# A change to a kernel

A Trainium2 kernel in Tile. Each change is traced through the code before it is run; then its result is given, and at the end why.

## The inputs

From the reference program:

~~~python
kernel_name = 'mk_hybrid_d1_jaxref_r4_f88e99'
~~~

The reference program's inputs, by name, type and shape:

~~~text
L0_attn_a_x: float32 [8, 1024, 256]
L0_attn_a_ln_w: float32 [256]
L0_attn_a_ln_b: float32 [256]
L0_attn_a_Wq: float32 [256, 256]
L0_attn_a_Wk: float32 [256, 256]
L0_attn_a_Wv: float32 [256, 512]
L0_attn_a_Wg: float32 [256, 512]
L0_attn_a_g_norm_w: float32 [128]
L0_attn_a_Wo: float32 [512, 256]
L0_attn_b_wq: float32 [256, 256]
L0_attn_b_bq: float32 [256]
L0_attn_b_wk: float32 [256, 256]
L0_attn_b_bk: float32 [256]
L0_attn_b_wv: float32 [256, 256]
L0_attn_b_bv: float32 [256]
L0_attn_b_wo: float32 [256, 256]
L0_attn_b_bo: float32 [256]
L0_attn_b_rel_bias: float32 [32, 16]
L0_ffn_W_r: float32 [256, 256]
L0_ffn_W_k: float32 [256, 256]
L0_ffn_W_v: float32 [256, 256]
L0_ffn_mu_r: float32 [256]
L0_ffn_mu_k: float32 [256]
~~~

## The kernel

This version passes the check below. Parts that the changes do not touch are left out, as marked.

~~~python
# ... lines 1 to 5 stand in the diff
from concourse import mybir
from concourse._compat import with_exitstack
F32 = mybir.dt.float32
F32R = mybir.dt.float32r
BF16 = mybir.dt.bfloat16
AF = mybir.ActivationFunctionType
ALU = mybir.AluOpType
AX = mybir.AxisListType
PSUM = bass.MemoryType.PSUM
DRAM = bass.MemoryType.DRAM
P = 128
B, T, D = 8, 1024, 256
NT = T // P
ND = D // P
HALF = 512
EPS = 1e-5
RH, RDK, RDV = 4, 64, 128
AH, AHD = 16, 16
# ... lines 24 to 49 stand in the diff
    ("ident", P), ("cos", NT * 32), ("sin", NT * 32), ("dec", 2 * RH), ("gc", RH // 2),
):
    _C[_name] = (_at, _at + _n)
    _at += _n
NCONST = _at
def constants():
    f = np.float32
    c = np.zeros((P, NCONST), f)
    def put(name, a):
        c[:, _C[name][0] : _C[name][1]] = a.reshape(P, -1)
    put("ident", np.eye(P, dtype=f))
    i = np.arange(P)
    inv = f(1.0) / f(10000.0) ** (np.arange(0, RDK, 2, dtype=f) / f(RDK))
    freqs = (np.arange(T, dtype=f)[:, None] * inv[None, :]).astype(f).astype(np.float64)
    tok = lambda a: a.astype(f).reshape(NT, P, 32).transpose(1, 0, 2)
    put("cos", tok(np.cos(freqs)))
    put("sin", tok(np.sin(freqs)))
    gamma = 1.0 - 2.0 ** (-5.0 - np.arange(RH))
    dec = np.concatenate(
# ... lines 69 to 71 left out
    put("dec", dec.astype(f))
    gc = np.zeros((P, RH // 2), f)
    for pr in range(RH // 2):
        gc[:RDK, pr] = gamma[2 * pr] ** P
        gc[RDK:, pr] = gamma[2 * pr + 1] ** P
    put("gc", gc)
    stat = np.zeros((2, NSTAT, T), f)
# ... lines 79 to 93 stand in the diff
        np.log(np.maximum(n, 1).astype(f) / f(half)) / f(np.log(MAXDIST / half)) * f(NBUCK - half)
    ).astype(np.int32)
    bucket = np.maximum(np.where(n < half, n, np.minimum(large, NBUCK - 1)), 0)
    assert (bucket[n >= P] == NBUCK - 1).all()
# ... lines 98 to 104 stand in the diff
    for k in ("Wq", "Wk", "Wv", "Wg", "Wo"):
        out["a_" + k] = a["L0_attn_a_" + k]
    chan = lambda v: v.reshape(ND, P).T
    out["a_ln"] = np.stack([chan(a["L0_attn_a_ln_w"]), chan(a["L0_attn_a_ln_b"])], axis=1)
    out["a_gn"] = a["L0_attn_a_g_norm_w"].reshape(P, 1)
    for k in ("W_r", "W_k", "W_v"):
        out["f_" + k] = a["L0_ffn_" + k].T
    out["f_mu"] = np.stack([chan(a["L0_ffn_mu_r"]), chan(a["L0_ffn_mu_k"])], axis=1)
    for k in ("wq", "wk", "wv", "wo"):
        out["b_" + k] = a["L0_attn_b_" + k].T
    out["b_bqk"] = np.stack([chan(a["L0_attn_b_bq"]), chan(a["L0_attn_b_bk"])], axis=1)
    out["b_bv"] = chan(a["L0_attn_b_bv"])
    out["b_bo"] = a["L0_attn_b_bo"].reshape(1, D)
    out["b_rel"] = a["L0_attn_b_rel_bias"]
    out.update(constants())
    return {k: np.ascontiguousarray(v) for k, v in out.items()}
@with_exitstack
def layer_kernel(ctx: ExitStack, tc: tile.TileContext, ap: dict, out: bass.AP):
    nc = tc.nc
    x = ap["x"]
    nc.scalar.add_instruction(
        mybir.InstLoadActFuncSet(
            name=nc.get_next_instruction_name(), act_func_set_id=0, ins=[], outs=[],
            engine=mybir.EngineType.Activation,
        )
    )
    cpool = ctx.enter_context(tc.tile_pool(name="const", bufs=1))
    work = ctx.enter_context(tc.tile_pool(name="work", bufs=2))
    psum = ctx.enter_context(tc.tile_pool(name="psum", bufs=2, space=PSUM))
# ... lines 134 to 164 stand in the diff
        return cm[:, _C[name][0] : _C[name][1]]
    ident = part("ident")
    cos = part("cos").rearrange("p (n d) -> p n d", n=NT)
    sin = part("sin").rearrange("p (n d) -> p n d", n=NT)
    dec, gc = part("dec"), part("gc")
    ln = const([P, 2, ND], "ln")
    nc.scalar.dma_start(ln, ap["a_ln"])
    halves = lambda shape, name: [const(shape, f"{name}{i}", F32R) for i in range(2)]
# ... lines 173 to 179 stand in the diff
            nc.scalar.copy(w[0][:, c], t)
            nc.vector.tensor_tensor(w[1][:, c], t, w[0][:, c], ALU.subtract)
    split(wqk, ("a_Wq", "a_Wk"))
    wo_a = const([P, RH, D], "wo_a")
    gn = const([P, 1], "gn")
# ... lines 185 to 187 left out
    mhalf = const([P, NT], "mhalf")
    nc.vector.memset(mhalf, -0.5)
    pms = [const([P, NT, 2, 4], f"pm{i}") for i in range(2)]
    for t in pms:
        nc.vector.memset(t, -3.0e38)
    vst = [const([P, 2, AH, VW], f"vst{i}") for i in range(1)]
    for t in vst:
# ... lines 195 to 209 stand in the diff
    wo_b = const([P, ND, D], "wo_b")
    bqk = const([P, 2, ND], "bqk")
    bo = const([2, D], "bo", F32R)
    ones = const([2, P], "ones", F32R)
    def next_ones():
        split(wv_a, ("a_Wv",))
        split(wg_a, ("a_Wg",))
        nc.scalar.dma_start(wo_a, ap["a_Wo"].rearrange("(h p) n -> p h n", p=P))
        nc.scalar.dma_start(gn, ap["a_gn"])
    def scale_out():
# ... lines 220 to 232 stand in the diff
            nc.vector.scalar_tensor_tensor(w[1], t, by, w[0], ALU.mult, ALU.subtract)
# ... lines 234 to 298 stand in the diff
        y = small([P, n], name + "_y", 4)
        nc.gpsimd.tensor_tensor(y, a, mhalf[:, :n], ALU.pow)
        t = small([P, n], name + "_t", 1)
        nc.gpsimd.tensor_tensor(t, y, y, ALU.mult)
        nc.gpsimd.tensor_tensor(t, t, a, ALU.mult)
        nc.gpsimd.tensor_scalar(t, t, -0.5, 1.5, ALU.mult, ALU.add)
        nc.gpsimd.tensor_tensor(y, y, t, ALU.mult)
        return y
    def rstd(var, n, scale, eps, name):
        a = small([P, n], name + "_a", 1)
        nc.gpsimd.tensor_scalar(a, var, scale, eps, ALU.mult, ALU.add)
        return power(a, n, name)
    def moments(xc, name):
        st = small([P, 2, 6], name + "_st", 1)
        mv = small([P, 2, 2], name + "_mv", 4)
# ... lines 314 to 317 left out
        nc.gpsimd.tensor_scalar(less, less, -1.0, 0.0, ALU.mult, ALU.add)
# ... lines 319 to 322 left out
    def turned(src, ps):
        p4 = ps.rearrange("p (c n t) -> p c n t", c=ND, n=2)
        for i in range(2):
            for c in range(ND):
                turn(p4[:, c, i, :], src[:, i, c * P : (c + 1) * P])
        return ps.rearrange("p (c t) -> p c t", c=ND)
    def product(a, b, name):
        m = small([P, 2], name, 4)
        nc.gpsimd.tensor_tensor(m, a, b, ALU.mult)
        return m
    def normed(xc, mv, rs, name):
        z = small([P, 2, D], "z", 2)
# ... lines 335 to 340 left out
    def rows_in(ap2, c):
        return ap2[c * CT : (c + 1) * CT, :].rearrange("(n p) d -> p n d", p=P)
    xc = {}
    def retention(b):
        norms = {}
        def prepare(c):
            t = tile2k("xc", 4).rearrange("p (n d) -> p n d", n=2)
# ... lines 348 to 350 left out
            a = small([P, 4], "a_a", 1)
            nc.gpsimd.tensor_scalar(a[:, 2:4], mv[:, :, 1], 1.0 + EPS, EPS * EPS, ALU.mult, ALU.add)
            nc.gpsimd.tensor_scalar(a[:, 0:2], mv[:, :, 1], 1.0, EPS, ALU.mult, ALU.add)
            rs = power(a, 4, "a")
            rs1, rz = rs[:, 0:2], rs[:, 2:4]
            s1, m1 = small([P, 2], "a_s1", 4), product(mv[:, :, 0], rs1, "a_m1")
            nc.gpsimd.tensor_scalar(s1, rs1, 1.0, 1.0, ALU.mult, ALU.add)
            norms[c] = mv, rz, s1, m1
        def turn_chunk(c):
# ... lines 360 to 366 left out
            ps = turned(z, misc("ntp"))
# ... lines 368 to 378 left out
        def project(n, w, name):
            ps = misc(name)
# ... lines 381 to 384 left out
        def queries_keys(n):
            qps = project(n, wqk, "qps")
# ... lines 387 to 400 left out
        def values(n):
            vps = project(n, wv_a, "vps")
# ... lines 403 to 406 left out
        def gates(n):
            gps = project(n, wg_a, "gps")
# ... lines 409 to 412 left out
        def turn_gated(n):
            gtp = misc("gtp")
# ... lines 415 to 419 left out
        def output(n, gT):
            wps = misc("wps")
# ... lines 422 to 427 left out
        def turned_heads(n):
            ta = tas[n]
            tps = misc("tps").rearrange("p (k t) -> p k t", k=4)
            for k in range(4):
                turn(tps[:, k, :], ta[:, k * P : (k + 1) * P])
            qb = qblks[n % 2]
            for hh in range(2):
                r = slice(hh * RDK, (hh + 1) * RDK)
                nc.scalar.copy(qb[r, :, hh, :], tps[r, 0:2, :])
            kT = small([P, 2, P], "kT", 2)
            nc.scalar.copy(kT, tps[:, 2:4, :])
            return qb, kT
        def scores(qb, kT):
            aps = misc("aps")
            for pr in range(2):
                mm(aps[:, pr * 256 : (pr + 1) * 256], kT[:, pr, :],
                   qb[:, pr].rearrange("p h t -> p (h t)"))
            at = tile2k("at")
            nc.scalar.copy(at, aps)
            a3 = at.rearrange("p (h t) -> p h t", h=RH)
            nc.gpsimd.affine_select(
                out=a3, in_=a3, pattern=[[0, RH], [1, P]], compare_op=ALU.is_ge, fill=0.0,
                base=0, channel_multiplier=-1,
            )
            return at
        def attend(n, qb, at, S):
            vs, gs = vss[n], gss[n]
            ops = misc("ops")
            for h in range(RH):
                o = ops[:, h * RDV : (h + 1) * RDV]
                if S is not None:
                    mm(o, qb[:, h // 2, h % 2, :], S[:, h // 2, :], True, False)
                mm(o, at[:, h * P : (h + 1) * P], vs[:, h * RDV : (h + 1) * RDV], S is None, True)
            ss = small([P, RH], "ss")
            junk = small([P, RDV], "junk", 1)
            for h in range(RH):
                nc.scalar.activation(
                    junk, ops[:, h * RDV : (h + 1) * RDV], AF.Square, accum_out=ss[:, h : h + 1]
                )
            nc.vector.tensor_tensor(gs, gs, ops, ALU.mult)
            ra = small([P, RH], "ao_a", 1)
            nc.vector.scalar_tensor_tensor(
                ra, ss, 1.0 / RDV, dec[:, RH : 2 * RH], ALU.mult, ALU.add
# ... lines 471 to 473 left out
            swift(b == 0).tensor_tensor(g3, g3, rr.unsqueeze(2).to_broadcast([P, RH, RDV]), ALU.mult)
        def state(n, S):
            ta, vs = tas[n], vss[n]
            sps = misc("sps")[:, : RH // 2 * RDV].rearrange("p (r v) -> p r v", v=RDV)
            for pr in range(2):
                for hh in range(2):
                    h = 2 * pr + hh
                    mm(sps[hh * RDK : (hh + 1) * RDK, pr],
                       ta[:, 256 + h * RDK : 256 + (h + 1) * RDK], vs[:, h * RDV : (h + 1) * RDV])
            S2 = small([P, RH // 2, RDV], "S", 2)
            if S is None:
                nc.vector.tensor_copy(S2, sps)
            else:
                nc.vector.tensor_tensor(S2, S, sps, ALU.add)
            for pr in range(RH // 2):
                nc.scalar.activation(S2[:, pr], S2[:, pr], AF.Copy, scale=gc[:, pr : pr + 1])
# ... lines 490 to 562 stand in the diff
            nc.gpsimd.memset(zT[:, :, 0:1], 0.0)
        else:
            nc.gpsimd.tensor_copy(zT[:, :, 0:1], lasts[name, b, ch - 1])
        nc.scalar.copy(zT[:, :, 1 : CT + 1], ps)
        prev, cur = zT[:, :, 0:CT], zT[:, :, 1 : CT + 1]
        xk = work.tile([P, ND, CT], F32, tag="xk" + own, name="xk", bufs=1)
        xr = work.tile([P, ND, CT], F32, tag="xr" + own, name="xr", bufs=1)
        eng.tensor_tensor(xk, cur, prev, ALU.subtract)
        for i, t in ((0, xr), (1, xk)):
            for c in range(ND):
# ... lines 573 to 586 stand in the diff
                for c in range(ND):
                    mm(ps[:, i * D : (i + 1) * D], src[:, c, i * P : (i + 1) * P], w[:, c],
                       c == 0, c == ND - 1)
            return ps
# ... lines 591 to 606 stand in the diff
        d = stk[s][b % 2, p]
# ... lines 608 to 626 stand in the diff
                    for c in range(ND):
# ... lines 628 to 635 stand in the diff
                for blk in range(2):
# ... lines 637 to 649 stand in the diff
                    mm3(vps[:, i * D : (i + 1) * D], [t[:, c, i * P : (i + 1) * P] for t in hT],
                        [t[:, c] for t in wb["wv"]], c == 0, c == ND - 1)
            vs = vst[0]
            nc.scalar.copy(
                vs[:, :, :, 0:AHD], vps.rearrange("p (n h d) -> p n h d", n=2, d=AHD)
            )
            for i in range(2):
                nc.sync.dma_start(
# ... lines 658 to 672 stand in the diff
            t, bass.AP(tensor=ud.tensor, offset=ud.offset + 2 * j * NU,
                       ap=[[1, P], [NU, 2], [1, 2 * P]]),
        )
        return t
    def maxima(b, j):
# ... lines 678 to 732 stand in the diff
        hank = [near_bias(2 * g + i, "hk2", 3) for i in range(2)]
        alone = b == B - 1 and g == NG - 1
        for hf in (1, 0):
            def near_of(kt):
                return [qr for qr in (NT - 2 - kt, NT - 1 - kt) if qr >= 0 and qr // 4 == hf]
            kts = sorted(range(NT), key=lambda kt: (not near_of(kt), kt))
            far = sum(not near_of(kt) for kt in kts)
            kts = [kt for n in range(NT) for kt in (kts[n : n + 1] + kts[NT - far + n : NT - far + n + 1])]
# ... lines 741 to 786 stand in the diff
            ri = small([P, 4, 4], "ri")
            nc.vector.reciprocal(ri, t4[:, :, :, AHD])
            on = work.tile([P, 4, 4 * AHD], F32, tag="on", name="on", bufs=1)
            nc.vector.tensor_tensor(
                on.rearrange("p n (h d) -> p n h d", d=AHD),
                t4[:, :, :, 0:AHD], ri.unsqueeze(3).to_broadcast([P, 4, 4, AHD]), ALU.mult,
            )
# ... lines 794 to 800 stand in the diff
            done.add(("w", b))
# ... lines 802 to 817 stand in the diff
                for k in range(ND):
                    mm(bps[:, i * D : (i + 1) * D], oT[:, k, i * P : (i + 1) * P], wo_b[:, k],
# ... lines 820 to 826 stand in the diff
    def lane(make):
        for b in range(B):
# ... lines 829 to 909 stand in the diff
        for k, v in arrays.items()
# ... lines 911 to 916 stand in the diff
~~~

## The check

Each version is built for the chip and then run in the instruction-level simulator with its race detector on. The run must end, and the outputs must be finite and agree with the reference within bounds. A version can fail by a data race, a semaphore race, a deadlock, NaN or inf, wrong values, a read of memory that it has not written, or a refusal by the build. The simulator fills memory that was never written with NaN and refuses most reads of bytes that still belong to an earlier tile. Tile gives a tile its slot at its first write; tiles of one tag take their slots in the order in which the code first writes them, while other ready work may be reordered; a deadlock over slots is found when the kernel is built.

## Change 1, to the kernel above

~~~diff
--- before.py
+++ after.py
@@ -1,5 +1,4 @@
 from contextlib import ExitStack
-import ml_dtypes
 import numpy as np
 import concourse.bass as bass
 import concourse.tile as tile
@@ -24,26 +23,31 @@
 NG = 4
 NPAIR = AH // 2
 NBUCK, MAXDIST = 32, 128
-Q_PARTS, K_PARTS = (0, 0, 1, 1, 0, 2), (0, 1, 0, 1, 2, 0)
+Q_PARTS, K_PARTS = (0, 0, 1), (0, 1, 0)
+NPART = 2
+HROWS = 64
 N_STEP = NT - 2
 NC, CT = 4, 2 * P
 VW = AHD + 1
-LEAD = 2
-NP1, NS2, NM = 2, 3, 2
-NH = 10
-BESIDE, PACE = 7.7, 32
-SUB = 2
-LP, LQ = 3.0, 6.0
-LF = 12.0
-EXTRA = 8
-LASTB, LASTG = 10.0, 5
+NJ = 5
+NE = 5
+LEAD = 40
+OTHERS = 1330.0
+START = 20.0
+SHARE = 1.08
 LATER = 1
-START = 100.0
-ROW_SHIFT = 6 * AHD
+RETAIN = 1.2
+ROW_SHIFT = 3 * AHD
 ROW_STEP = ROW_SHIFT + 2
-NSTAT = P - ROW_SHIFT
-assert ROW_STEP + 3 * N_STEP <= P
+NSTAT = HROWS - ROW_SHIFT
+assert ROW_STEP + NPART * N_STEP <= HROWS
 NU = 3 * P - 1
+HOLD = {
+    "s": 2.2, "p": 2.4, "qps": 3.6, "vps": 3.2, "gps": 3.4, "gtp": 1.6, "wps": 1.8, "tps": 2.2,
+    "aps": 2.0, "ops": 4.2, "sps": 1.4, "ntp": 2.6, "ftp": 1.6, "kps": 2.0, "rps": 2.0, "yps": 2.1,
+    "btp": 2.3, "qkp": 3.0, "bvp": 2.6, "obt": 1.6, "bop": 2.0, "otp": 1.8, "mxp": 1.2,
+    "ups": 1.5, "bps": 1.5,
+}
 _C = {}
 _at = 0
 for _name, _n in (
@@ -79,15 +83,15 @@
     blk = np.arange(T) // P
     stat[1, 0:2] = 1.0
     for s in range(N_STEP):
-        for part in range(3):
-            r = 2 + 3 * s + part
+        for part in range(NPART):
+            r = 2 + NPART * s + part
             stat[0, r] = (blk >= s + 2)[::-1]
             stat[1, r] = blk == s
-    far = np.zeros((NSTAT, 4), f)
-    far[0:2, 3] = 1.0
+    far = np.zeros((NSTAT, NPART + 1), f)
+    far[0:2, NPART] = 1.0
     for s in range(N_STEP):
-        for part in range(3):
-            far[2 + 3 * s + part, part] = 1.0
+        for part in range(NPART):
+            far[2 + NPART * s + part, part] = 1.0
     n = (NU - 1 - np.arange(NU)) - (P - 1)
     half = NBUCK // 2
     large = half + (
@@ -98,7 +102,7 @@
     hot = np.zeros((NBUCK, NU), f)
     hot[bucket, np.arange(NU)] += 1.0
     hot[0] -= 1.0
-    return {"c_main": c, "c_stat": stat.astype(ml_dtypes.bfloat16), "c_far": far, "c_hot": hot}
+    return {"c_main": c, "c_stat": stat, "c_far": far, "c_hot": hot}
 def laid_out(inp):
     a = {k: np.asarray(v) for k, v in inp.items()}
     out = {"x": a["L0_attn_a_x"]}
@@ -134,31 +138,43 @@
     dram = ctx.enter_context(tc.tile_pool(name="dram", bufs=1, space=DRAM))
     def const(shape, name, dt=F32):
         return cpool.tile(shape, dt, tag=name, name=name)
-    def bank(tag, name, bufs):
-        return psum.tile([P, HALF], F32, tag=tag, name=name, bufs=bufs)
+    def tile2k(tag, bufs=1, dt=F32):
+        return work.tile([P, HALF], dt, tag=tag, name=tag, bufs=bufs)
+    banks = psum.tile([P, 7, HALF], F32, tag="banks", name="banks", bufs=1)
+    until = [0.0] * 7
+    clock = [0.0]
+    def lend(name, n):
+        best = None
+        for b in range(7) if n == 1 else (0, 2, 4):
+            at = max(clock[0], *until[b : b + n]) if n == 2 else max(clock[0], until[b])
+            mate = 0.0 if n == 2 or b == 6 else max(0.0, 0.5 - 0.1 * max(0.0, until[b ^ 1] - at))
+            if best is None or (at + mate, at) < best[:2]:
+                best = (at + mate, at, b)
+        _, at, b = best
+        clock[0] = at
+        until[b : b + n] = [at + HOLD[name]] * n
+        return b
+    def room(n):
+        if n == 1:
+            return min(until)
+        return min(max(until[b], until[b + 1]) for b in (0, 2, 4))
     def misc(name):
-        return bank("m", name, NM)
-    order = mybir.DependencyInfo(mybir.DependencyClass.NoSync, mybir.DependencyReason.DATA)
-    queue = {"lane": None}
-    marks = []
-    def on_pe(ins):
-        lane = queue["lane"]
-        if lane is not None:
-            if queue.get(lane) is not None:
-                tc.add_manual_dep(ins.ins if hasattr(ins, "ins") else ins, queue[lane], order, reason="lane")
-            if len(marks) > PACE:
-                tc.add_manual_dep(ins.ins if hasattr(ins, "ins") else ins, marks[-1 - PACE], order, reason="pace")
-            queue[lane] = (ins.ins if hasattr(ins, "ins") else ins).name
-        else:
-            queue["main"] = (ins.ins if hasattr(ins, "ins") else ins).name
-        return ins
-    def mm(o, lhsT, rhs, start=True, stop=True):
-        on_pe(nc.tensor.matmul(o, lhsT, rhs, start=start, stop=stop))
+        return banks[:, lend(name, 1), :]
+    def pair(name):
+        b = lend(name, 2)
+        return banks[:, b : b + 2, :]
+    def mm(o, lhsT, rhs, start=True, stop=True, share=1.0):
+        nc.tensor.matmul(o, lhsT, rhs, start=start, stop=stop)
+        n = 1
+        for d in rhs.shape[1:]:
+            n *= d
+        clock[0] += share * (0.005 + (4 if rhs.dtype == F32 else 1) * max(n, 64) / 2400.0)
     def mm3(o, lhsT, rhs, first, last):
         for n, (i, j) in enumerate(((1, 0), (0, 1), (0, 0))):
             mm(o, lhsT[i], rhs[j], first and n == 0, last and n == 2)
     def turn(o, i):
-        on_pe(nc.tensor.transpose(o, i, ident))
+        nc.tensor.transpose(o, i, ident)
+        clock[0] += 0.11
     cm = const([P, NCONST], "cm")
     nc.scalar.dma_start(cm, ap["c_main"])
     def part(name):
@@ -173,7 +189,7 @@
     wqk, wv_a, wg_a = (halves([P, ND, 2 * D], n) for n in ("wqk", "wv_a", "wg_a"))
     def split(w, names):
         for c in range(ND):
-            t = work.tile([P, HALF], F32, tag="e", name="wt", bufs=4)
+            t = tile2k(f"xo{c % 2}", 2)
             for s, k in enumerate(names):
                 n = 2 * D // len(names)
                 nc.scalar.dma_start(t[:, s * n : (s + 1) * n], ap[k][c * P : (c + 1) * P])
@@ -195,15 +211,13 @@
         nc.gpsimd.memset(t[:, :, :, AHD:VW], 1.0)
     acc = psum.tile([P, HALF], F32, tag="acc", name="acc", bufs=1)
     nc.vector.memset(acc, 0.0)
-    stk = [dram.tile([2, P // AHD, AH, AHD, T], BF16, name=f"stk{i}", tag=f"stk{i}") for i in range(2)]
+    stk = [dram.tile([2, HROWS // AHD, AH, AHD, T], F32, name=f"stk{i}", tag=f"stk{i}") for i in range(2)]
     vd = [dram.tile([NG, NT, P, 4 * VW], F32, name=f"vd{i}", tag=f"vd{i}") for i in range(2)]
     xd = [dram.tile([T, D], F32, name=f"xd{i}", tag=f"xd{i}") for i in range(B)]
     od = [dram.tile([NT, P, D], F32, name=f"od{i}", tag=f"od{i}") for i in range(B)]
     ud = dram.tile([AH, NU], F32, name="ud", tag="ud")
     def small(shape, name, bufs=2, dt=F32):
         return work.tile(shape, dt, tag=name, name=name, bufs=bufs)
-    def tile2k(tag, bufs=1, dt=F32):
-        return work.tile([P, HALF], dt, tag=tag, name=tag, bufs=bufs)
     mu = const([P, 2, ND], "mu")
     wf = {k: const([P, ND, D], k) for k in ("W_r", "W_k", "W_v")}
     wb = {k: halves([P, ND, D], "b" + k) for k in ("wq", "wk", "wv")}
@@ -220,13 +234,13 @@
         nc.vector.tensor_scalar(wo_a, wo_a, gn, 0.5, ALU.mult, ALU.mult)
     def later():
         while ("q", 0, LATER) not in done:
-            yield 0
+            yield None
         nc.sync.dma_start(mu, ap["f_mu"])
         for k, t in wf.items():
             nc.sync.dma_start(t, ap["f_" + k].rearrange("(c p) n -> p c n", p=P))
         nc.vector.tensor_scalar(wf["W_v"], wf["W_v"], 0.5, None, ALU.mult)
         for k, w in wb.items():
-            t = work.tile([P, ND, D], F32, tag="e", name="wt", bufs=4)
+            t = tile2k("xo0", 2).rearrange("p (c n) -> p c n", c=ND)
             nc.sync.dma_start(t, ap["b_" + k].rearrange("(c p) n -> p c n", p=P))
             by = AHD**-0.5 if k == "wq" else 1.0
             nc.scalar.activation(w[0], t, AF.Copy, scale=by)
@@ -234,65 +248,65 @@
         nc.sync.dma_start(wo_b, ap["b_wo"].rearrange("(c p) n -> p c n", p=P))
         nc.sync.dma_start(bqk, ap["b_bqk"])
         nc.vector.tensor_scalar(bqk[:, 0, :], bqk[:, 0, :], AHD**-0.5, None, ALU.mult)
-        yield 0.1
+        yield 3.0
         rel = small([NBUCK, AH], "rel", 1)
         nc.sync.dma_start(rel, ap["b_rel"])
-        hot = tile2k("e", 4)
+        hot = tile2k("xo1", 2)
         nc.sync.dma_start(hot[:NBUCK, :NU], ap["c_hot"])
         ups = misc("ups")
         mm(ups[:AH, :NU], rel, hot[:NBUCK, :NU])
-        usb = tile2k("e", 4)
+        usb = tile2k("xo1", 2)
         nc.vector.tensor_copy(usb[:AH, :NU], ups[:AH, :NU])
         nc.sync.dma_start(ud, usb[:AH, :NU])
-        yield 2
-        bv, bo1 = small([P, ND], "bv", 1), tile2k("e", 4)[0:1, :D]
+        yield 3.0
+        bv, bo1 = small([P, ND], "bv", 1), tile2k("ob0")[0:1, :D]
         nc.sync.dma_start(bv, ap["b_bv"])
         nc.sync.dma_start(bo1, ap["b_bo"])
         bps = misc("bps")
         for c in range(ND):
             mm(bps[0:1, :D], bv[:, c : c + 1], wo_b[:, c], c == 0, c == ND - 1)
         nc.vector.tensor_tensor(bo1, bo1, bps[0:1, :D], ALU.add)
-        bos = [tile2k("e", 4, F32R)[0:1, :D] for _ in range(2)]
-        one = tile2k("e", 4)[0:2, :P]
+        bos = [tile2k("xo1", 2, F32R)[0:1, :D] for _ in range(2)]
+        one = tile2k("ob1")[0:2, :P]
         nc.vector.memset(one, 1.0)
         nc.vector.tensor_copy(ones, one)
         nc.vector.tensor_copy(bos[0], bo1)
         nc.vector.tensor_tensor(bos[1], bo1, bos[0], ALU.subtract)
-        both = tile2k("e", 4)[0:2, :D]
+        both = tile2k("xo0", 2)[0:2, :D]
         for i in range(2):
             nc.sync.dma_start(both[i : i + 1], bos[i].bitcast(F32))
         nc.vector.tensor_copy(bo, both)
-        yield 4
+        yield 1.0
         c_stat = ap["c_stat"]
         for i in range(2):
-            for r in range(ROW_SHIFT, P, AHD):
-                nc.sync.dma_start(
-                    stk[0][i, r // AHD],
-                    bass.AP(tensor=c_stat.tensor, offset=c_stat.offset + (r - ROW_SHIFT) * T,
-                            ap=[[0, AH], [T, AHD], [1, T]]),
-                )
-        stat = work.tile([P, T], BF16, tag="k", name="stat", bufs=NH)
+            nc.sync.dma_start(
+                stk[0][i, ROW_SHIFT // AHD],
+                bass.AP(tensor=c_stat.tensor, offset=c_stat.offset, ap=[[0, AH], [T, AHD], [1, T]]),
+            )
+        stat = work.tile([P, T], F32, tag="k", name="stat", bufs=NJ)
         nc.sync.dma_start(stat[:NSTAT], c_stat[1])
-        far = small([NSTAT, 4], "far", 1)
+        far = small([NSTAT, NPART + 1], "far", 1)
         nc.sync.dma_start(far, ap["c_far"])
         d31, d0 = small([NSTAT, AH], "d31", 1), small([NSTAT, AH], "d0", 1)
         nc.sync.dma_start(d31, ap["b_rel"][NBUCK - 1].partition_broadcast(NSTAT))
         nc.sync.dma_start(d0, ap["b_rel"][0].partition_broadcast(NSTAT))
         nc.vector.tensor_tensor(d31, d31, d0, ALU.subtract)
         fac = small([NSTAT, AH], "fac", 1)
-        nc.vector.tensor_scalar(fac, d31, 0.0, far[:, 3:4], ALU.mult, ALU.add)
-        for part in range(3):
-            db = small([NSTAT, AH], f"db{part}", 1, BF16)
+        nc.vector.tensor_scalar(fac, d31, 0.0, far[:, NPART : NPART + 1], ALU.mult, ALU.add)
+        for part in range(NPART):
+            db = small([NSTAT, AH], f"db{part}", 1, F32R)
             nc.vector.tensor_copy(db, d31)
-            nc.vector.tensor_tensor(d31, d31, db, ALU.subtract)
-            nc.vector.scalar_tensor_tensor(fac, db, far[:, part : part + 1], fac, ALU.mult, ALU.add)
+            nc.vector.tensor_tensor(d31, d31, db.bitcast(F32), ALU.subtract)
+            nc.vector.scalar_tensor_tensor(
+                fac, db.bitcast(F32), far[:, part : part + 1], fac, ALU.mult, ALU.add
+            )
         for h in range(AH):
-            kr = work.tile([P, T], BF16, tag="k", name="kr", bufs=NH)[:NSTAT]
+            kr = work.tile([P, T], F32, tag="k", name="kr", bufs=NJ)[:NSTAT]
             nc.vector.tensor_scalar(kr, stat[:NSTAT], fac[:, h : h + 1], None, ALU.mult)
             for i in range(2):
-                nc.sync.dma_start(stk[1][i, ROW_SHIFT // AHD :, h], kr)
+                nc.sync.dma_start(stk[1][i, ROW_SHIFT // AHD, h], kr)
             if h % 4 == 3:
-                yield 0.1
+                yield 0.0
     def swift(alone):
         return nc.vector if alone else nc.gpsimd
     def power(a, n, name):
@@ -490,73 +504,73 @@
             return S2
         S, gT = None, None
         while len(xc) >= 4:
-            yield 0
+            yield None
         prepare(0)
-        yield 0.1
+        yield 7.0
         nTs[0] = turn_chunk(0)
-        yield 2
+        yield RETAIN
         queries_keys(0)
         if b == 0:
             next_ones()
-        yield 6
+        yield RETAIN
         values(0)
         while len(xc) >= 4:
-            yield 0
+            yield None
         prepare(1)
-        yield 6
+        yield RETAIN
         qb, kT = turned_heads(0)
-        yield 2
+        yield RETAIN
         gates(0)
         if b == 0:
             scale_out()
-        yield 6
+        yield RETAIN
         at = scores(qb, kT)
-        yield 4
+        yield RETAIN
         for n in range(NT):
             more = n + 1 < NT
             if more:
                 queries_keys(n + 1)
                 done.add(("q", b, n + 1))
-                yield 6
+                yield RETAIN
             if n > 0:
                 gT = turn_gated(n - 1)
-                yield 2
+                yield RETAIN
             if more:
                 values(n + 1)
-                yield 6
+                yield RETAIN
             attend(n, qb, at, S)
-            yield 8
+            yield RETAIN
             if more:
                 S = state(n, S)
-                yield 4
+                yield RETAIN
             if n > 0:
                 output(n - 1, gT)
-                yield 8
+                yield RETAIN
             if more:
                 qb, kT = turned_heads(n + 1)
-                yield 2
+                yield RETAIN
                 gates(n + 1)
-                yield 6
+                yield RETAIN
                 if n % 2 == 0 and n + 2 < NT:
                     nTs[n // 2 + 1] = turn_chunk(n // 2 + 1)
                     if n // 2 + 2 < NC:
                         while len(xc) >= 4:
-                            yield 0
+                            yield None
                         prepare(n // 2 + 2)
-                    yield 2
+                    yield RETAIN
                 at = scores(qb, kT)
-                yield 4
+                yield RETAIN
         gT = turn_gated(NT - 1)
-        yield 2
+        yield RETAIN
         output(NT - 1, gT)
-        yield 8
+        yield RETAIN
     lasts = {}
     def ffn_chunk(xt, b, ch, name, own):
         eng = swift(name == "f" and b == 0 or name == "g" and b == B - 1)
         mv, rs = stats(xt, name)
-        yield 0.1
+        yield 7.0
         while ch > 0 and (name, b, ch - 1) not in lasts:
-            yield 0
+            yield None
         ps = turned(normed(xt, mv, rs, name), misc("ftp"))
         zT = work.tile([P, ND, CT + 1], F32, tag="zT" + own, name="zT", bufs=1)
         if ch == 0:
@@ -573,14 +587,14 @@
                 nc.vector.scalar_tensor_tensor(t[:, c], xk[:, c], mu[:, i, c : c + 1], prev[:, c], ALU.mult, ALU.add)
         lasts[name, b, ch] = small([P, ND, 1], name + "_last")
         nc.gpsimd.tensor_copy(lasts[name, b, ch], zT[:, :, CT : CT + 1])
-        yield 2
+        yield 5.0
         kps = misc("kps").rearrange("p (d t) -> p d t", d=ND)
         for d in range(ND):
             for c in range(ND):
                 mm(kps[:, d], wf["W_k"][:, c, d * P : (d + 1) * P], xk[:, c], c == 0, c == ND - 1)
         nc.scalar.activation(xk, kps, AF.Relu)
         eng.tensor_tensor(xk, xk, xk, ALU.mult)
-        yield 8
+        yield 0.8
         def to_tokens(src, w, name):
             ps = misc(name)
             for i in range(2):
@@ -591,16 +605,16 @@
         rps = to_tokens(xr, wf["W_r"], "rps")
         er = xr.rearrange("p c t -> p (c t)")
         nc.scalar.activation(er, rps, AF.Tanh, scale=0.5)
-        yield 8
+        yield 1.8
         yps = to_tokens(xk, wf["W_v"], "yps")
         nc.vector.scalar_tensor_tensor(er, er, 1.0, yps, ALU.add, ALU.mult)
         xf = xt.rearrange("p n d -> p (n d)")
         eng.tensor_tensor(xf, xf, er, ALU.add)
-        yield 8
+        yield 2.5
     def ffn_front(b):
         for c in range(NC):
             while ("r", b, c) not in done:
-                yield 0
+                yield None
             yield from ffn_chunk(xc[b, c], b, c, "f", "f")
             done.add(("f", b, c))
     def rows_of(s, b, t0, p):
@@ -608,19 +622,19 @@
         return bass.AP(tensor=d.tensor, offset=d.offset + t0, ap=[[T, P], [P * T, 2], [1, CT]])
     def project_b(b):
         while b >= 2 and (("w", b - 2) not in done or ("p", b - 2) not in done):
-            yield 0
+            yield None
         for ch in range(NC):
             while ("f", b, ch) not in done:
-                yield 0
+                yield None
             mv, rs = stats(xc[b, ch], "b")
-            yield 0.1
+            yield 7.0
             xt = xc.pop((b, ch))
             ps = turned(normed(xt, mv, rs, "b"), misc("btp"))
             nc.sync.dma_start(rows_in(xd[b], ch), xt)
             hT = [work.tile([P, ND, CT], F32R, tag=f"hT{i}", name="hT", bufs=1) for i in range(2)]
             nc.scalar.copy(hT[0], ps)
             nc.vector.tensor_tensor(hT[1], ps, hT[0], ALU.subtract)
-            yield 2
+            yield 2.2
             for s, w in ((0, "wq"), (1, "wk")):
                 ps = misc("qkp").rearrange("p (k t) -> p k t", k=2)
                 for blk in range(2):
@@ -628,8 +642,8 @@
                         mm3(ps[:, blk], [t[:, c, blk * P : (blk + 1) * P] for t in wb[w]],
                             [t[:, c] for t in hT], c == 0, c == ND - 1)
                 pt = [
-                    work.tile([P, 2, CT], BF16, tag=f"qk{i}", name=f"qk{i}", bufs=2)
-                    for i in range(3)
+                    work.tile([P, 2, CT], F32R, tag=f"qk{i}", name=f"qk{i}", bufs=2)
+                    for i in range(NPART)
                 ]
                 res = work.tile([P, 2, CT], F32, tag="res", name="res", bufs=1)
                 step = slice(None, None, -1) if s == 0 else slice(None)
@@ -637,13 +651,11 @@
                     bias = bqk[:, s, blk : blk + 1]
                     nc.scalar.activation(res[:, blk, step], ps[:, blk], AF.Identity, bias=bias)
                 nc.scalar.copy(pt[0], res)
-                swift(b == 0).tensor_tensor(res, res, pt[0], ALU.subtract)
-                swift(b == 0).tensor_scalar(pt[1], res, 1.0, 0.0, ALU.mult, ALU.add)
-                swift(b == 0).tensor_tensor(pt[2], res, pt[1], ALU.subtract)
+                swift(b == 0).tensor_tensor(pt[1], res, pt[0], ALU.subtract)
                 t0 = (NC - 1 - ch if s == 0 else ch) * CT
                 for p, i in enumerate((Q_PARTS, K_PARTS)[s]):
-                    nc.sync.dma_start(rows_of(s, b, t0, p), pt[i])
-                yield 6
+                    nc.sync.dma_start(rows_of(s, b, t0, p), pt[i].bitcast(F32))
+                yield 0.3
             vps = misc("bvp")
             for i in range(2):
                 for c in range(ND):
@@ -658,15 +670,23 @@
                     vd[b % 2][:, 2 * ch + i].rearrange("g p w -> p g w"),
                     vs[:, i].rearrange("p (g h) d -> p g (h d)", g=NG),
                 )
-            yield 6
+            yield 0.3
         done.add(("j", b))
     stacks = {}
-    def load_head(b, h):
-        q = work.tile([P, T], BF16, tag="q", name="q", bufs=NH)
-        k = work.tile([P, T], BF16, tag="k", name="k", bufs=NH)
-        for s, t in ((0, q), (1, k)):
-            nc.sync.dma_start(t, stk[s][b % 2, :, h])
-        stacks[b, h] = (q, k)
+    def load_pair(b, j):
+        q = work.tile([P, T], F32R, tag="q", name="q", bufs=NJ)
+        k = work.tile([P, T], F32R, tag="k", name="k", bufs=NJ)
+        for hh in range(2):
+            for s, t in ((1, k), (0, q)):
+                nc.sync.dma_start(
+                    t[hh * HROWS : (hh + 1) * HROWS, :].bitcast(F32), stk[s][b % 2, :, 2 * j + hh]
+                )
+        stacks[b, j] = (q, k)
+    def two(ps, q, k, qc, kc, queries):
+        for hh in range(2):
+            r = slice(hh * HROWS, (hh + 1) * HROWS)
+            a, m = (k[r, kc], q[r, qc]) if not queries else (q[r, qc], k[r, kc])
+            mm(ps[:, hh, :], a, m, share=0.5)
     def near_bias(j, tag, bufs):
         t = work.tile([P, 2, 2 * P], F32, tag=tag, name=tag, bufs=bufs)
         nc.sync.dma_start(
@@ -678,55 +698,56 @@
         pm = pms[j % 2]
         hank = near_bias(j, "hk1", 2)
         junk = work.tile([P, 2 * P], BF16, tag="jmax", name="jmax", bufs=1)
+        q, k = stacks[b, j]
         for qr in range(NT):
             qb = NT - 1 - qr
             for hf in range(2):
-                for hh in range(2):
-                    q, k = stacks[b, 2 * j + hh]
-                    t = bank("p1", "p1", NP1)
-                    mm(t, q[:, qr * P : (qr + 1) * P], k[:, hf * HALF : (hf + 1) * HALF])
-                    near = [kb for kb in (qb - 1, qb) if kb >= 0 and kb // 4 == hf]
-                    base = 2 * hf
-                    if near:
-                        c0, c1 = (near[0] % 4) * P, (near[-1] % 4 + 1) * P
-                        h0 = (near[0] - qb + 1) * P
+                t = pair("p")
+                two(t, q, k, slice(qr * P, (qr + 1) * P), slice(hf * HALF, (hf + 1) * HALF), True)
+                near = [kb for kb in (qb - 1, qb) if kb >= 0 and kb // 4 == hf]
+                base = 2 * hf
+                rest = t
+                if near:
+                    c0, c1 = (near[0] % 4) * P, (near[-1] % 4 + 1) * P
+                    h0 = (near[0] - qb + 1) * P
+                    for hh in range(2):
                         nc.vector.tensor_tensor_reduce(
-                            out=junk[:, : c1 - c0], in0=t[:, c0:c1],
+                            out=junk[:, : c1 - c0], in0=t[:, hh, c0:c1],
                             in1=hank[:, hh, h0 : h0 + c1 - c0],
                             scale=1.0, scalar=-3.0e38, op0=ALU.add, op1=ALU.max,
                             accum_out=pm[:, qr, hh, base : base + 1],
                         )
-                        if c0 == 0:
-                            rest = t[:, c1:]
-                        elif c1 == HALF:
-                            rest = t[:, :c0]
-                        else:
-                            rest = t.rearrange("p (a w) -> p a w", w=P)[:, 0:4:3, :]
-                        nc.vector.tensor_reduce(
-                            pm[:, qr, hh, base + 1 : base + 2], rest,
-                            AX.X if len(rest.shape) == 2 else AX.XY, ALU.max,
-                        )
+                    base += 1
+                    if c0 == 0:
+                        rest = t[:, :, c1:]
+                    elif c1 == HALF:
+                        rest = t[:, :, :c0]
                     else:
-                        nc.vector.tensor_reduce(pm[:, qr, hh, base : base + 1], t, AX.X, ALU.max)
-                    yield
+                        rest = t.rearrange("p h (a w) -> p h a w", w=P)[:, :, 0:4:3, :]
+                nc.vector.tensor_reduce(
+                    pm[:, qr, :, base], rest, AX.X if len(rest.shape) == 3 else AX.XY, ALU.max
+                )
+                yield
+    def shift(b, j):
+        pm = pms[j % 2]
         mx = small([P, 2, NT], "mx")
         nc.vector.tensor_reduce(
             mx.rearrange("p h n -> p n h"), pm, AX.X, ALU.max, negate=True
         )
-        ps = bank("p1", "mxp", NP1)
-        on_pe(nc.tensor.transpose(ps[: 2 * NT, :P], mx.rearrange("p h n -> p (h n)"), ident))
-        mr = small([2 * NT, 2, P], "mr", 2, BF16)
+        ps = misc("mxp")
+        turn(ps[: 2 * NT, :P], mx.rearrange("p h n -> p (h n)"))
+        mr = small([2 * NT, 2, P], "mr", 2, F32R)
         nc.scalar.copy(mr[:, 0, :], ps[: 2 * NT, :P])
         nc.vector.tensor_tensor(mr[:, 1, :], ps[: 2 * NT, :P], mr[:, 0, :], ALU.subtract)
-        md = dram.tile([2, NT, 2, P], BF16, name="md", tag="md", bufs=3)
-        nc.sync.dma_start(md.rearrange("h n s t -> (h n) s t"), mr)
+        md = dram.tile([2, NT, 2, P], F32, name="md", tag="md", bufs=3)
+        nc.sync.dma_start(md.rearrange("h n s t -> (h n) s t"), mr.bitcast(F32))
+        q, _ = stacks[b, j]
         for hh in range(2):
-            q, _ = stacks[b, 2 * j + hh]
+            r = hh * HROWS + ROW_SHIFT
             nc.sync.dma_start(
-                q[ROW_SHIFT : ROW_SHIFT + 2, :].rearrange("s (n t) -> s n t", n=NT),
+                q[r : r + 2, :].bitcast(F32).rearrange("s (n t) -> s n t", n=NT),
                 md[hh].rearrange("n s t -> s n t"),
             )
-        yield
     def weigh(b, g):
         va = work.tile([P, NT, 4 * VW], F32, tag="va", name="va", bufs=2)
         nc.sync.dma_start(va, vd[b % 2][g].rearrange("n p w -> p n w"))
@@ -741,46 +762,52 @@
             kts = list(dict.fromkeys(kts))
             turns = [kts, [kts[n ^ 1] for n in range(NT)]]
             def values(n, es):
-                for j, e in enumerate(es):
-                    kt = turns[j % 2][n]
-                    mm(acc[32 * j : 32 * j + VW, :], va[:, kt, j * VW : (j + 1) * VW], e,
-                       n == 0, n == NT - 1)
+                for j in range(4):
+                    kt = turns[j // 2][n]
+                    mm(acc[32 * j : 32 * j + VW, :], va[:, kt, j * VW : (j + 1) * VW],
+                       es[j // 2][:, j % 2, :], n == 0, n == NT - 1, share=0.28)
             last = None
             for n in range(NT):
                 es = []
-                for jj in range(4):
-                    kt = turns[jj % 2][n]
+                for pr in range(2):
+                    kt = turns[pr][n]
                     near = near_of(kt)
-                    q, k = stacks[b, 4 * g + jj]
-                    ps = bank("s2", "s2", NS2)
-                    mm(ps, k[:, kt * P : (kt + 1) * P], q[:, hf * HALF : (hf + 1) * HALF])
-                    e = work.tile([P, HALF], F32, tag="e", name="e", bufs=4)
+                    q, k = stacks[b, 2 * g + pr]
+                    ps = pair("s")
+                    two(ps, q, k, slice(hf * HALF, (hf + 1) * HALF), slice(kt * P, (kt + 1) * P), False)
+                    e = work.tile([P, 2, HALF], F32, tag="e2", name="e2", bufs=NE)
                     if near:
                         c0, c1 = (near[0] % 4) * P, (near[-1] % 4 + 1) * P
                         h0 = (near[0] - (NT - 2 - kt)) * P
-                        u = hank[jj // 2][:, jj % 2, h0 : h0 + c1 - c0]
+                        u = hank[pr][:, :, h0 : h0 + c1 - c0]
+                        part = e[:, :, c0:c1]
                         if alone:
-                            nc.vector.tensor_tensor(e[:, c0:c1], ps[:, c0:c1], u, ALU.add)
+                            nc.vector.tensor_tensor(part, ps[:, :, c0:c1], u, ALU.add)
                         else:
-                            nc.scalar.copy(e[:, c0:c1], ps[:, c0:c1])
-                            nc.gpsimd.tensor_tensor(e[:, c0:c1], e[:, c0:c1], u, ALU.add)
-                        for a0, a1 in ((0, c0), (c1, HALF)):
-                            if a1 > a0:
-                                nc.scalar.activation(e[:, a0:a1], ps[:, a0:a1], AF.Exp)
-                        nc.scalar.activation(e[:, c0:c1], e[:, c0:c1], AF.Exp)
+                            nc.scalar.copy(part, ps[:, :, c0:c1])
+                            nc.gpsimd.tensor_tensor(part, part, u, ALU.add)
+                        if c0 == P and c1 == 3 * P:
+                            cut4 = lambda t: t.rearrange("p h (a w) -> p h a w", w=P)[:, :, 0:4:3, :]
+                            nc.scalar.activation(cut4(e), cut4(ps), AF.Exp)
+                        else:
+                            for a0, a1 in ((0, c0), (c1, HALF)):
+                                if a1 > a0:
+                                    nc.scalar.activation(e[:, :, a0:a1], ps[:, :, a0:a1], AF.Exp)
+                        nc.scalar.activation(part, part, AF.Exp)
                     else:
                         nc.scalar.activation(e, ps, AF.Exp)
                     es.append(e)
-                    if jj < 3:
-                        yield
+                    if pr == 0:
+                        yield True
                 if last is not None:
                     values(*last)
                 last = (n, es)
-                yield
+                yield True
             values(*last)
-            o = tile2k("e", 4)
+            o = tile2k("o")
             nc.scalar.copy(o, acc)
-            tp = bank("s2", "otp", NS2)
+            yield False
+            tp = misc("otp")
             t4 = tp.rearrange("p (n h d) -> p n h d", n=4, d=32)
             for i in range(4):
                 turn(tp[:, i * P : (i + 1) * P], o[:, i * P : (i + 1) * P])
@@ -794,7 +821,6 @@
             nc.sync.dma_start(
                 od[b][4 * hf : 4 * hf + 4, :, 64 * g : 64 * g + 64].rearrange("n p d -> p n d"), on
             )
-            yield
             if g == NG - 1:
                 done.add(("w", b, 1 - hf))
         if g == NG - 1:
@@ -802,16 +828,17 @@
     def back(b, odd):
         for c in range(odd, NC, 2):
             while ("w", b, c // 2) not in done:
-                yield 0
+                yield None
             xt = work.tile([P, 2, D], F32, tag=f"xo{odd}", name="xo", bufs=2)
             nc.sync.dma_start(xt, rows_in(xd[b], c))
             qr = NT - 2 - 2 * c
             on = work.tile([P, 2, D], F32, tag=f"ob{odd}", name="ob", bufs=1)
             nc.sync.dma_start(on, od[b][qr : qr + 2].rearrange("n p d -> p n d"))
+            yield 6.0
             ps = turned(on, misc("obt"))
             oT = on.rearrange("p n d -> p (n d)").rearrange("p (c t) -> p c t", c=ND)
             nc.scalar.copy(oT[:, :, ::-1], ps)
-            yield 2
+            yield 1.5
             bps = misc("bop")
             for i in range(2):
                 mm(bps[:, i * D : (i + 1) * D], ones, bo, True, False)
@@ -820,7 +847,7 @@
                        False, k == ND - 1)
             xf = xt.rearrange("p n d -> p (n d)")
             nc.vector.tensor_tensor(xf, xf, bps, ALU.add)
-            yield 8
+            yield 1.5
             yield from ffn_chunk(xt, b, c, "g", str(odd))
             nc.sync.dma_start(rows_in(out[b], c), xt)
     done = set()
@@ -829,81 +856,96 @@
             yield from make(b)
     def ahead(b):
         while b >= 2 and ("j", b - 2) not in done:
-            yield 0
+            yield None
         yield from retention(b)
-    def others():
-        yield from later()
-    def mostly():
-        for b in range(B):
-            yield from ahead(b)
     def even(b):
         yield from back(b, 0)
     def odd(b):
         yield from back(b, 1)
-    fronts = [
-        (i, make)
-        for i, make in enumerate((lane(project_b), lane(ffn_front), mostly(), others()))
-    ]
-    backs = [(len(fronts) + i, make) for i, make in enumerate((lane(even), lane(odd)))]
-    clock = [0.0]
-    LAG0 = {0: LF, 1: LF, 2: 0.0, 3: 0.0}
-    LAG2 = {0: LP, 1: LP, 2: LQ, 3: 0.0}
-    stamp = {}
-    def step(lanes, lag=None):
+    fronts = [[lane(project_b), 0.0], [lane(ffn_front), 0.0], [lane(ahead), 0.0], [later(), 0.0]]
+    backs = [[lane(even), 0.0], [lane(odd), 0.0]]
+    spent = [0.0]
+    def step(lanes, now):
         for _ in range(len(lanes)):
-            i, g = lanes.pop(0)
-            if lag is not None and clock[0] - stamp.get(i, -1e9) < lag[i]:
-                lanes.append((i, g))
+            entry = lanes.pop(0)
+            if now is not None and entry[1] > now:
+                lanes.append(entry)
                 continue
-            queue["lane"] = i
-            cost = next(g, None)
-            queue["lane"] = None
-            if cost is not None:
-                lanes.append((i, g))
-            if cost:
-                clock[0] += cost
-                stamp[i] = clock[0]
-                return cost
-        return None
-    def beside(credit, until=None):
-        while until not in done if until else credit > 0.0:
-            cost = step(fronts, None if marks else LAG2 if ('r', 0, 3) in done else LAG0) or step(fronts) or step(backs)
-            if cost is None:
-                assert until is None
+            at = clock[0]
+            rest = next(entry[0], "end")
+            if rest == "end":
+                continue
+            lanes.append(entry)
+            if rest is not None:
+                entry[1] = clock[0] + rest
+                spent[0] += clock[0] - at
+                return True
+        return False
+    def soonest():
+        return min((e[1] for e in fronts + backs), default=0.0)
+    def alone(until=None):
+        while until not in done if until else fronts or backs:
+            if step(fronts, clock[0]) or step(backs, clock[0]):
+                continue
+            late = [e[1] for e in fronts + backs if e[1] > clock[0]]
+            if late:
+                clock[0] = min(late)
+            elif not (step(fronts, None) or step(backs, None)):
+                assert until is None and not fronts and not backs
                 break
-            credit -= cost
-        return min(credit, 0.0)
+    def beside(credit):
+        while credit > 0.0:
+            at = clock[0]
+            if not (step(fronts, at) or step(backs, at)):
+                break
+            credit -= clock[0] - at
+        return credit
     def all_maxima():
+        todo = None
+        load_pair(0, 0)
         for b in range(B):
             for j in range(NPAIR):
-                if j == 0:
-                    beside(0.0, ("j", b))
-                for h in (2 * j, 2 * j + 1):
-                    load_head(b, h)
-                yield from maxima(b, j)
-            done.add(("p", b))
+                after = (b, j + 1) if j + 1 < NPAIR else (b + 1, 0)
+                for n, _ in enumerate(maxima(b, j)):
+                    if n == 0 and after[0] < B:
+                        if after[1] == 0:
+                            alone(("j", after[0]))
+                        load_pair(*after)
+                    if n == 2 and todo is not None:
+                        shift(*todo)
+                        todo = None
+                    if n == 2 * NT - 1:
+                        todo = (b, j)
+                        if j == NPAIR - 1:
+                            done.add(("p", b))
+                    yield
+        yield
+        shift(*todo)
+        yield
     def all_weighed():
         for b in range(B):
             for g in range(NG):
                 yield from weigh(b, g)
+    alone(("j", 0))
     first, second = all_maxima(), all_weighed()
-    beside(0.0, ("j", 0))
-    if START:
-        beside(START)
-    for _ in range(LEAD * (4 * NT + 1) + EXTRA):
+    total = B * NG * 2 * (2 * NT + 1)
+    left = OTHERS - spent[0]
+    for _ in range(LEAD):
         next(first)
+        beside(START / LEAD)
     credit = 0.0
-    for n, _ in enumerate(second):
-        next(first, None)
-        if n % SUB == SUB - 1:
-            marks.append(queue["main"])
-            clock[0] += 2.5 * SUB
-            credit = beside(credit + (BESIDE if n < (B * NG - LASTG) * (8 * NT + 2) else LASTB) * SUB / 3.667)
-    beside(1e9)
+    for n, unit in enumerate(second):
+        if unit:
+            next(first, None)
+        credit = beside(min(credit + SHARE * (OTHERS - spent[0]) / (total - n), 6.0))
+    alone()
+    print("others", spent[0], "clock", clock[0], "before", left)
 def kernel(**inputs):
     import concourse.bacc as bacc
     from concourse.bass_utils import run_bass_kernel_spmd
-    nc = bacc.Bacc("TRN2", target_bir_lowering=False, num_devices=1)
+    nc = bacc.Bacc(
+        "TRN2", target_bir_lowering=False, num_devices=1, dynamic_dma_scratch_size=1024
+    )
     arrays = {f"in_{k}": v for k, v in laid_out(inputs).items()}
     aps = {
         k[3:]: nc.dram_tensor(k, v.shape, mybir.dt.from_np(v.dtype), kind="ExternalInput").ap()
@@ -911,6 +953,7 @@
     }
     out = nc.dram_tensor("out_0", (B, T, D), F32, kind="ExternalOutput").ap()
     with tile.TileContext(nc, schedule_with_timeline_sim=True) as tc:
-        layer_kernel(tc, aps, out)
+        with tc.manual_schedule(engines={mybir.EngineType.PE}):
+            layer_kernel(tc, aps, out)
     r = run_bass_kernel_spmd(nc, [arrays], core_ids=[0])
     return r.results[0]["out_0"]
~~~

### Trace

1. The hunks in order.
- Constants: 2 F32R parts, `HROWS = 64`, `ROW_SHIFT = 48`, `ROW_STEP = 50`, `NSTAT = 16`, `NJ = 5`, `NE = 5`, `LEAD = 40`, table `HOLD`.
- `constants()`: stat and far rows use NPART; `c_stat` becomes fp32.
- PSUM: one tile `banks` [P,7,512], lent by `lend`, `misc` and `pair`; the manual PE edges go.
- `split` and `later`: tag "e" becomes "xo0", "xo1", "ob0", "ob1".
- DRAM `stk` becomes [2,4,16,16,T] F32.
- Retention, ffn and back: yields become times.
- `project_b`: two F32R parts.
- `load_head` becomes `load_pair`, plus `two`; the end of `maxima` moves to `shift`.
- `weigh`: pairs of heads, e2 [P,2,512], tile "o".
- Driver: `step`, `alone`, `beside`, `all_maxima`.
- Build: DMA scratch 1024, manual schedule on PE.

2. Rows of the contraction. 3 products × 16 = 48 rows, the shift at 48 and 49, steps at 50 + 2s + part with s ≤ 5, last 61. The assert reads 50 + 12 = 62 ≤ 64. Parts (0,0,1) against (0,1,0) give q0k0, q0k1 and q1k0. `stk[0][i, 3]` is [16,16,T], matching the AP `[[0,AH],[T,AHD],[1,T]]`. `stk[1][i, 3, h]` is [16,T], matching `kr`. Indices 0 to 2 come from `rows_of`, so all 64 rows have a writer. Rows 14 and 15 of stat take no step entry and rest on the `np.zeros` start.

3. Factor values. `far[0:2, 2] = 1` makes fac 1 on the shift rows; `far[2+2s+part, part] = 1` picks one db part. That value is already rounded to F32R, and stat is 0 or 1, so `kr` stays representable. Two F32R parts with three products is the scheme of `mm3`. The dropped term is low times low. No precision fault is visible.

4. PSUM size. 7 + 1 (`acc`) = 8 banks, exactly the 16 KiB per partition. All lending names (ups, bps, ftp, kps, rps, yps, btp, qkp, bvp, obt, bop, otp, mxp, ntp, qps, vps, gps, gtp, wps, tps, aps, ops, sps, s, p) are keys of HOLD.

5. Could a bank be lent again before its holder's reads are emitted? One tile means no slot protects it, only access order. `maxima`: pair, two, reduces, then yield. `weigh`: the exps precede `yield True`. `kps`, `rps`, `yps`, `qkp`, `bvp`, `obt`, `bop`, `tps`, `aps`, `ops`, `sps`: each is read before the next yield or lend. `otp` is lent after `yield False` and read in that same stretch. The evacuations of `qps`, `vps`, `gps`, `gtp` and `wps` are left out. On the printed lines every later writer follows the readers, and Tile orders the overlap.

6. Row tiles. `two` runs K=64 at partitions 0 and 64. The Trainium skill's PSUM page says two TensorE writes from different row tiles into one bank × quadrant collide. Here `ps[:, hh, :]` with b in (0,2,4) puts hh=0 in an even bank and hh=1 in the odd one. Any other writer of those banks follows an evacuation on another engine. `acc` only takes K=128 matmuls at partitions 0, 32, 64 and 96, one quadrant each.

7. Heads and keys. Head 4g+j equals 2(2g+j//2)+j%2; `es[j // 2][:, j % 2, :]` and `turns[j // 2]` agree with `turns[pr]`, and the va column j*VW fits. For queries=True, lhsT is q [64,128] and rhs k [64,512]. For False, lhsT is k at kt and rhs is q at hf. Shapes match 512-wide banks. The 4-D `rest` reduces XY to [P,2], the shape of `pm[:, qr, :, base]`.

8. Shift before use. Pair p takes first-units 16p+1 to 16p+16; shift(p) falls at 16(p+1)+3. `weigh(g)` starts at first-count 40+32g; it needs shift(2g+1), at 35+32g. Closed. Last: 1024 maxima units, a bare yield at 1025, shift at 1026; the last weigh starts at 40+992 = 1032. The other pm buffer is in use meanwhile through `j % 2`.

9. Slots of q and k. Pair 2g+5 is loaded at first-count 65+32g, which is weigh unit about 25+32g, while pair 2g is read until unit 32+32g. Six pairs against NJ = 5: a deadlock? The new pair is first read by PE in `maxima` at count 81+32g, unit 41, after unit 32. Only PE has a fixed order (`engines={PE}`); the load on SP is deferred while other ready DMAs go. PE units 25 to 32 need pairs up to 2g+4, whose load at 49+32g took the slot of pair 2g-1, free since unit 32g. No cycle follows. Even pairs 2g+6 load at 81+32g, after weigh g.

10. Other slots under in-order PE. e2: two of `last` plus two current is 4 ≤ 5. "xo1" in `later`: hot, usb, then two bos, with 2 slots; hot dies at the `ups` matmul and usb at the `ud` DMA before each bos write. "ob0" and "ob1" have one user each there, long before `back`. The k tag: stat plus rotating kr fits 5, and all are released once `later` ends.

11. Is `later` finished before `load_pair(0, 0)`? It starts at ("q",0,1) and needs about 7 time units; `alone(("j", 0))` spans most of retention(0), with RETAIN 1.2 between dozens of pieces. `wf` and `mu` are emitted in its first stretch, before any ("r",0,c) could follow the n=1 work.

12. Does `alone` stop or assert early? At (b,7,0) it asks for j(b+1), which for b+1 ≥ 2 needs w and p of b-1. Weigh is at unit about 128b+72, past 128b, so w(b-1) is set; p(b-1) was set earlier. At the end, ended lanes leave empty lists, so the assert holds.

13. Operands. DMAs bitcast the F32R side to F32, and the other side is F32, so no cast on HWDGE. A matmul reading F32R bytes written by such a DMA is new; the Trainium skill does not say it is refused, and the bytes are rounded values. GpSimd writes `pt[1]` in F32R in SBUF only, never touching PSUM.

14. SBUF growth. e 8 KiB becomes e2 20 KiB, o +2, qk parts 6 to 8, mr +1; q and k stay 40 KiB. That is about +17 KiB against 15 KiB returned by the scratch. Hidden tiles prevent a total; net growth is small. No GpSimd-issued DMA is printed that would need the scratch.

15. Weighing: no certain fault found. The riskiest new access is the sixth pair's load into five slots, closed by the first PE read of it coming after weigh g and by only PE being ordered. Remaining doubts are the build's view of F32R bytes from DMA and the space. The forecast is a pass.

Verdict before the run: it passes the check (chance of passing: 70 in 100).

### Result

The version passed the check.

## Why change 1 passed

A near version deadlocked:

~~~text
DeadlockException: Deadlock detected!
Tile zT_9438 (needed by I-9439, InstMemset from kernel.py::577) is waiting for a slot of tag 'zT0' of pool 'work' (bufs=1); all of that tag's slots are held by zT_7873.
Tile k_7191 (needed by I-7192, InstDMACopy from kernel.py::681) is waiting for a slot of tag 'k' (without tag= or offset=, a tile's tag is its name) of pool 'work' (bufs=5); all of that tag's slots are held by k_5285, k_5595, k_6051, k_6459, k_6856.
[cut]
~~~

From that version to this one:

~~~diff
--- before.py
+++ after.py
@@ -799,13 +799,13 @@
                     es.append(e)
                     if pr == 0:
-                        yield
+                        yield True
                 if last is not None:
                     values(*last)
                 last = (n, es)
-                yield
+                yield True
             values(*last)
             o = tile2k("o")
             nc.scalar.copy(o, acc)
-            yield
+            yield False
             tp = misc("otp")
             t4 = tp.rearrange("p (n h d) -> p n h d", n=4, d=32)
@@ -935,6 +935,7 @@
         beside(START / LEAD)
     credit = 0.0
-    for n, _ in enumerate(second):
-        next(first, None)
+    for n, unit in enumerate(second):
+        if unit:
+            next(first, None)
         credit = beside(min(credit + SHARE * (OTHERS - spent[0]) / (total - n), 6.0))
     alone()
~~~

Five slots (`bufs=NJ`) serve tags `q` and `k`, and `manual_schedule` fixes PE order. The maxima units may then run ahead of the weighing units only by a bounded lead.

A group of `weigh` has 2 × 16 = 32 `yield True`, and two pairs of `maxima` have 2 × 16 = 32 units. Because `if unit:` skips `next(first, None)` on `yield False`, the lead stays at 40. Pair 2g+5 is first read by PE at count 81+32g, after True unit 41+32g. Pair 2g, whose slot it needs, is last read before the yield of unit 31+32g.

The near version advanced `first` on all 34 yields of a group. Before the last read of pair 2g, 71+34g maxima units had been emitted. This reaches 81+32g at g = 5, so PE must run the maxima of pair 15 before the last scores of pair 10, whose slot pair 15 needs.

The message fits: `k_7191` waits while five `k` tiles hold the tag. It names no pair, so pairs 10 and 15 are likely. The `zT_9438` line is likely a consequence. The rule comes from the code (`NJ`, PE order, yield counts) and the message. The simulator's pass settles nothing about the chip.

The trace in hindsight. The forecast was right. Step 9 decided it: six pairs against five slots, closed by the first PE read at 81+32g. It used the 32-unit period without naming `yield False` or `if unit:` as what holds it.

One figure there is false: "pair 2g is read until unit 32+32g". The last score of pair 2g comes before the yield of unit 31+32g; pair 2g+1 is the one read before 32+32g. The margin is one unit larger.

Step 5 rests partly on left-out evacuations. Step 11 rests on a time estimate and on left-out lines for `("r", b, c)`. Step 14 could form no total. The pass settles that the build accepts the F32R bytes brought by DMA and that SBUF space suffices.

To carry over. When two generators are interleaved under a fixed PE order and share a slot ring, count the advances per period on both sides, since a surplus of two per group uses up a margin that looks ample in the first group. Compare the first read of the newest tile with the last read of the tile whose slot it takes, over all groups.
